# A change to a kernel

A Trainium2 kernel in raw Bass. Each change is traced through the code before it is run; then its result is given, and at the end why.

## The inputs

The reference program's inputs, by name, type and shape:

~~~text
x: float32 [4, 1024, 256]
ctx_1024: float32 [4, 154, 256]
g_xattn: float32 [1]
g_ffn: float32 [1]
L0_xattn_w_sim: float32 [768]
L0_xattn_b_sim: float32 [1]
L0_xattn_W_qv: float32 [1024, 256]
L0_xattn_b_qv: float32 [256]
L0_ffn_w_gate: float32 [768, 256]
L0_ffn_w_up: float32 [768, 256]
L0_ffn_w_down: float32 [256, 768]
~~~

## The kernel

This version passes the check below. Parts that the changes do not touch are left out, as marked.

~~~python
from contextlib import ExitStack
import concourse.bass as bass
from concourse import mybir
from concourse.alu_op_type import AluOpType as ALU
F32 = mybir.dt.float32
F32R = mybir.dt.float32r
F16 = mybir.dt.float16
BF16 = mybir.dt.bfloat16
I16 = mybir.dt.int16
U16 = mybir.dt.uint16
I32 = mybir.dt.int32
ACT = mybir.ActivationFunctionType
AX = mybir.AxisListType
RMAX = bass.bass_isa.ReduceOp.max
ds = bass.ds
P = 128
B, S, D = 4, 1024, 256
J = 154
JP = J // 2
FF = 768
KD = D // P
KF = FF // P
TOK = B * S
TB = S // P
NP = TB // 2
PT = 2 * P
HALF = TOK // 2
NU = 2 * KF
CH = 512
NC = TOK // CH
CD = 256
ND = TOK // CD
SLOTS = 4
QB = 32
NB = FF * D // P // QB
WE = FF * D // P
QMAX = 32767.0
EPS = 1e-12
LN_EPS = 1e-5
COLS = 320
W_SCALE = 2.0 ** 11
def build(nc, x, ctx, g_xattn, g_ffn, w_sim, b_sim, w_qv, b_qv, w_gate, w_up, w_down, out):
    x1_dram = nc.dram_tensor("x1_scratch", (TOK, D), F32, kind="Internal").ap()
    base = -(-nc.sbuf_base // 64) * 64
# ... lines 45 to 50 left out
    def place(where, name, shape, dt, size_of={F32: 4, F32R: 4, I32: 4, F16: 2, BF16: 2, I16: 2, U16: 2}):
        n = size_of[dt]
        for k in shape[1:]:
            n *= k
        at = where[0]
        where[0] += -(-n // 32) * 32
        assert where[0] <= where[1], (name, where)
        return nc.alloc_sbuf_tensor_at(name, shape, dt, offset=at)
# ... lines 59 to 62 left out
    r_wu = region(2 * KD * FF * 2)
# ... lines 64 to 66 left out
    def copy_of(r):
        return [r[0], r[1]]
    ident = place(r_own, "ident", [P, P], F32)
    cols = place(r_own, "cols", [P, COLS], F32)
    used = [0]
    def col(n=1):
        used[0] += n
        assert used[0] <= COLS
        return cols[:, used[0] - n:used[0]]
# ... lines 76 to 103 left out
    wv = place(a, "wv", [P, 4 * KD, D], F32)
# ... lines 105 to 117 left out
    cw = place(a, "cw", [JP, 3, 2, D], F32)
    a = copy_of(r_wd)
    cbi = place(a, "cbi", [P, 2, J], F32)
    cxT = place(a, "cxT", [P, KD, J], F32)
    row = place(a, "row", [1, D + 3], F32)
    w2b = place(a, "w2b", [P, KD, P], F32)
    wcol = place(a, "wcol", [P, 3 * KD], F32)
    a = copy_of(r_tmp)
    yb = place(a, "yb", [P, 2, 2, D], F32)
    sc = place(a, "sc", [P, 3, 2, J], F32)
    cp = place(a, "cp", [P, 2, KD, J], F32)
    diag = place(a, "diag", [P, P], F32)
    ones = place(a, "ones", [P, P], F32)
    st = place(a, "st", [P, 2, 6], F32)
    mv = col(4 * TB).rearrange("p (b t s) -> p b t s", b=2, s=2)
    vp, rstd, nmr = col(2 * TB), col(2 * TB), col(2 * TB)
# ... lines 134 to 137 left out
    eb = col(TB)
    ymx = col(B * NP)
    gmx, umx, pmx, omx = col(NU), col(NU), col(NU), col(NU)
    c_m1, c_ngm, c_es, c_rs, c_hc = col(), col(), col(), col(), col(KD)
    c_t2 = col(2)
    c_tx, c_tf = c_t2[:, 0:1], c_t2[:, 1:2]
    c_bs = col()
    c_sm, c_sa, c_pw, c_wt, c_dn = col(), col(), col(), col(), col(3)
    c_loc, c_all = col(5), col(5)
    c_sx, c_ix, c_kg, c_kgq, c_ku, c_kuq = (col() for _ in range(6))
# ... lines 148 to 150 left out
    ps = [nc.alloc_psum_tensor(f"ps{i}", [P, 4, 512], F32) for i in range(2)]
    hT_bank, s_bank, a_bank, y_bank = (ps[0][:, i, :] for i in range(4))
    m_bank, hq_bank = ps[1][:, 0, :], ps[1][:, 1, :]
    f_bank = [ps[1][:, 2, :], ps[1][:, 3, :]]
    x_v = x.rearrange("b (t p) d -> p (b t) d", p=P)
    ctx_v = ctx.rearrange("b (k p) d -> b p k d", p=JP)
    wqv_v = w_qv.rearrange("(k p) n -> p k n", p=P)
    wsim_v = w_sim.rearrange("(k p) -> p k", p=P)
    x1_v = x1_dram.rearrange("(t p) d -> p t d", p=P)
    out_v = out.rearrange("b (t p) d -> p (b t) d", p=P)
    with ExitStack() as stack:
        def sem(name):
            return stack.enter_context(nc.semaphore(name))
        x0_in = [sem(f"x0_in{i}") for i in range(NP)]
        xr_in = [sem(f"xr_in{i}") for i in range(1, B)]
        cx_in = [sem(f"cx_in{i}") for i in range(B)]
        small_in, wqv_in = sem("small_in"), sem("wqv_in")
        wffn_in = [sem(f"wffn_in{i}") for i in range(3)]
        x1_out = sem("x1_out")
        xo_in = [sem(f"xo_in{i}") for i in range(SLOTS)]
        out_out = [sem(f"out_out{i}") for i in range(SLOTS)]
        const_a, ident_rdy, mhalf_rdy, ones_rdy, rows_ps, tanh_rdy, bs_rdy, w2b_rdy = map(
            sem, ("const_a", "ident_rdy", "mhalf_rdy", "ones_rdy", "rows_ps", "tanh_rdy", "bs_rdy", "w2b_rdy"))
        bn_done, mv_done, vp_done, rstd_rdy, nmr_rdy, h_rdy = map(
            sem, ("bn_done", "mv_done", "vp_done", "rstd_rdy", "nmr_rdy", "h_rdy"))
        cxT_ps, cxT_rdy, cbi_ps, cbi_rdy, cp_rdy, cw_ps, cw_rdy = map(
            sem, ("cxT_ps", "cxT_rdy", "cbi_ps", "cbi_rdy", "cp_rdy", "cw_ps", "cw_rdy"))
        hT_ps, hT_rdy, sc_ps, nm_rdy, exp_rdy, ri_rdy, a_rdy = map(
            sem, ("hT_ps", "hT_rdy", "sc_ps", "nm_rdy", "exp_rdy", "ri_rdy", "a_rdy"))
        at_ps, aT_rdy, hq_ps, pr_rdy = map(sem, ("at_ps", "aT_rdy", "hq_ps", "pr_rdy"))
        m1_rdy, diag_rdy, m_ps, ngm_rdy, eb_rdy, hc_ps, crs_rdy, hc_rdy, we_rdy = map(
            sem, ("m1_rdy", "diag_rdy", "m_ps", "ngm_rdy", "eb_rdy", "hc_ps", "crs_rdy", "hc_rdy", "we_rdy"))
        f_ps, x1_rdy, bn2_done, mv2_done, vp2_done, rstd2_rdy, y_rdy, ym_done, yT_ps, yT_rdy = map(
            sem, ("f_ps", "x1_rdy", "bn2_done", "mv2_done", "vp2_done", "rstd2_rdy", "y_rdy", "ym_done", "yT_ps", "yT_rdy"))
        wchain, wall_rdy, wdiag_rdy, wm_ps, wri_rdy, wq_rdy, wqi_rdy, wqf_rdy, wn_rdy, wt_ps, wth_rdy, wt_rdy = map(
# ... lines 186 to 200 left out
        LAG = 7
        N = B * NP
        W_AT = [10, 14, 18]
        w_banks = [hT_bank, s_bank, a_bank]
        def w_part(m, q, low):
            if m == 2:
                return (wdh, wdl)[low][:, 2 * q:2 * q + 2, :].rearrange("p k n -> p (k n)")
            return ((wgh, wgl), (wuh, wul))[m][low][:, :, q * D:(q + 1) * D]
        def w_seen(m, q):
            return w_banks[q] if m == 2 else w_banks[q].rearrange("p (k n) -> p k n", k=KD)
        def place_of(n):
            return n // NP, n % NP, (n // NP) % 2
        def ge(eng, s, n):
            if not isinstance(n, int) or n > 0:
                eng.wait_ge(s, n)
# ... lines 216 to 254 left out
                sp.wait_ge(out_out[i], 16 * (ND // SLOTS))
        @block.gpsimd
        def _(pool):
            pool.memset(ident[:], 0.0).then_inc(const_a, 1)
            pool.memset(mhalf, -0.5).then_inc(mhalf_rdy, 1)
            pool.memset(ones[:], 1.0).then_inc(ones_rdy, 1)
            pool.wait_ge(const_a, 1)
            pool.affine_select(out=ident[:], in_=ident[:], compare_op=ALU.not_equal, fill=1.0, base=0,
                               pattern=[[-1, P]], channel_multiplier=1).then_inc(ident_rdy, 1)
            def row_std(i, b, lo, hi):
                pool.wait_ge(vp_done, i + 1)
                q = slice((b % 2) * TB + lo, (b % 2) * TB + hi)
                pool.tensor_tensor(rstd[:, q], vp[:, q], mhalf[:, 0:hi - lo], ALU.pow).then_inc(rstd_rdy, 1)
            def y_std(n):
                pool.wait_ge(vp2_done, n + 1)
                pool.tensor_tensor(rstd2, vp2, mhalf[:, 0:2], ALU.pow).then_inc(rstd2_rdy, 1)
            def weight_q(m, i):
                if i == 0:
                    pool.wait_ge(wri_rdy, m + 1)
                n = slice(i * NB // 2, (i + 1) * NB // 2)
                wm = wr[:, m, :].rearrange("p (n k) -> p n k", k=QB)[:, n, :]
                pool.tensor_tensor(wm, wm, wri[:, n].unsqueeze(2).broadcast_to([P, NB // 2, QB]), ALU.mult).then_inc(wq_rdy, 1)
            def weight_n(m):
                pool.wait_ge(wqf_rdy, m + 1)
                wm = wr[:, m, :].rearrange("p (n k) -> p n k", k=QB)
                pool.tensor_tensor(wm, wm, wsc[:].unsqueeze(2).broadcast_to([P, NB, QB]), ALU.mult).then_inc(wn_rdy, 1)
            pool.wait_ge(mhalf_rdy, 1)
            for s in range(NP):
                row_std(s, 0, 2 * s, 2 * s + 2)
            for m in range(N + LAG):
                if LAG <= m:
                    y_std(m - LAG)
                if m % NP == 2 and m // NP + 1 < B:
                    row_std(NP + m // NP, m // NP + 1, 0, TB)
                for i in range(3):
                    if m in (W_AT[i], W_AT[i] + 1):
                        weight_q(i, m - W_AT[i])
                    if m == W_AT[i] + 2:
                        weight_n(i)
            for n in range(1, 5):
                pool.wait_ge(loc_rdy, n)
                pool.partition_all_reduce(c_all[:, n:n + 1], c_loc[:, n:n + 1], P, RMAX).then_inc(all_rdy, 1)
        @block.tensor
        def _(pe):
            def turn_context(b):
                pe.wait_ge(cx_in[b], 16)
                ge(pe, hc_rdy, b - 1)
                for k in range(2):
                    for d in range(KD):
                        tr = pe.transpose(m_bank[:, d * J + k * JP:d * J + (k + 1) * JP],
                                          cx[0:JP, b % 2, k, d * P:(d + 1) * P], ident[0:JP, 0:JP])
                tr.then_inc(cxT_ps, 1)
            def context_bias(b):
                pe.wait_ge(cxT_rdy, b + 1)
                for d in range(KD):
                    mm = pe.matmul(m_bank[:, 0:J], w2b[:, d, :], cxT[:, d, :], start=(d == 0), stop=(d == KD - 1))
                mm.then_inc(cbi_ps, 1)
            def context_w(b):
                pe.wait_ge(cbi_rdy, b + 1)
                pe.wait_ge(wqv_in, 16)
                for k in range(2):
                    o_ = m_bank[0:JP, k * D:(k + 1) * D]
                    for d in range(KD):
                        pe.matmul(o_, cxT[:, d, k * JP:(k + 1) * JP], wv[:, KD + d, :], start=(d == 0), stop=False)
                    mm = pe.matmul(o_, ones[0:1, 0:JP], row[0:1, 0:D], start=False, stop=True)
                mm.then_inc(cw_ps, 1)
            def turn_h(n):
                b, s, par = place_of(n)
                pe.wait_ge(h_rdy, n + 1)
                ge(pe, hT_rdy, n)
                for d in range(KD):
                    for t in range(2):
                        tr = pe.transpose(hT_bank[:, d * PT + t * P:d * PT + (t + 1) * P],
                                          h[:, par, 2 * s + t, d * P:(d + 1) * P], ident[:])
                tr.then_inc(hT_ps, 1)
            def score(n):
                b, s, par = place_of(n)
                pe.wait_ge(hT_rdy, n + 1)
                pe.wait_ge(cp_rdy, b + 1)
                ge(pe, nm_rdy, n)
                for t in range(2):
                    q = slice(s * PT + t * P, s * PT + (t + 1) * P)
                    for d in range(KD):
                        mm = pe.matmul(s_bank[:, t * J:(t + 1) * J], hT[:, par, d, q], cp[:, par, d, :],
                                       start=d == 0, stop=d == KD - 1)
                mm.then_inc(sc_ps, 1)
            def turn_a(n):
                pe.wait_ge(a_rdy, n + 1)
# ... lines 343 to 348 left out
            def attend(n):
                b, s, par = place_of(n)
                pe.wait_ge(aT_rdy, n + 1)
                ge(pe, pr_rdy, n)
                q = slice(s * PT, (s + 1) * PT)
                for d in range(KD):
                    for k in range(2):
                        mm = pe.matmul(hq_bank[:, d * PT:(d + 1) * PT], cx[0:JP, par, k, d * P:(d + 1) * P],
                                       aT[0:JP, par, k, q], start=k == 0, stop=k == 1)
                mm.then_inc(hq_ps, 1)
            def project(n):
                b, s, par = place_of(n)
                pe.wait_ge(pr_rdy, n + 1)
                if s == 0:
                    pe.wait_ge(cw_rdy, b + 1)
                    pe.wait_ge(we_rdy, b + 1)
                ge(pe, x1_rdy, n - 1)
                for t in range(2):
                    q = slice(s * PT + t * P, s * PT + (t + 1) * P)
                    o_ = f_bank[n % 2][:, t * D:(t + 1) * D]
                    for k in range(2):
                        pe.matmul(o_, aT[0:JP, par, k, q], cw[0:JP, b % 3, k, :], start=k == 0, stop=False)
                    for d in range(KD):
                        pe.matmul(o_, prT[:, par, d, q], wv[:, 2 * KD + d, :], start=False, stop=False)
                    for d in range(KD):
                        mm = pe.matmul(o_, hT[:, par, d, q], we[:, par, d, :], start=False, stop=d == KD - 1)
                mm.then_inc(f_ps, 1)
            def turn_y(n):
                pe.wait_ge(y_rdy, n + 1)
# ... lines 378 to 383 left out
            def batch_max(b):
                pe.wait_ge(diag_rdy, b + 1)
                pe.wait_ge(cw_rdy, min(b + 2, B))
                pe.matmul(m_bank[:, 0:P], ones[:], diag[:], start=True, stop=True).then_inc(m_ps, 1)
            def batch_sum(b):
                par = b % 2
                if NP * (b + 1) + 2 in W_AT:
                    pe.wait_ge(wall_rdy, W_AT.index(NP * (b + 1) + 2) + 1)
                pe.wait_ge(ngm_rdy, b + 1)
                pe.wait_ge(eb_rdy, b + 1)
                for d in range(KD):
                    for t in range(TB):
                        pe.matmul(m_bank[:, d:d + 1], h[:, par, t, d * P:(d + 1) * P], eb[:, t:t + 1],
                                  start=(t == 0), stop=(t == TB - 1))
                pe.matmul(m_bank[:, KD:KD + 1], ones[:], c_es, start=True, stop=True).then_inc(hc_ps, 1)
            def weight_max(m):
                pe.wait_ge(wdiag_rdy, m + 1)
                pe.wait_ge(ngm_rdy, W_AT[m] // NP)
                pe.matmul(m_bank[:, 0:P], ones[:], diag[:], start=True, stop=True).then_inc(wm_ps, 1)
            def turn_w(m):
                pe.wait_ge(wn_rdy, m + 1)
                if m == 0:
                    pe.wait_ge(hT_rdy, N)
                    pe.wait_ge(nm_rdy, N)
                    pe.wait_ge(aT_rdy, N)
                for q in range(3):
                    if m >= 1:
                        pe.wait_ge(wt_rdy, 3 * (m - 1) + q + 1)
                    for i in range(2):
                        for k in range(2):
                            at = (2 * q + i) * D + k * P if m < 2 else k * FF + (2 * q + i) * P
                            to = k * D + i * P if m < 2 else i * D + k * P
                            tr = pe.transpose(w_banks[q][:, to:to + P], wr[:, m, at:at + P], ident[:])
                    tr.then_inc(wt_ps, 1)
            pe.wait_ge(ident_rdy, 1)
            pe.wait_ge(ones_rdy, 1)
            pe.wait_ge(small_in, 16 * 5)
            pe.matmul(m_bank[:, 0:3], ones[0:1, :], row[0:1, D:D + 3], start=True, stop=True).then_inc(rows_ps, 1)
            pe.wait_ge(tanh_rdy, 1)
            pe.wait_ge(bs_rdy, 1)
            turn_context(0)
            pe.wait_ge(w2b_rdy, KD)
            context_bias(0)
            for m in range(N + LAG + 1):
                b, s = m // NP, m % NP
                if s == 1 and 1 <= b <= B:
                    batch_max(b - 1)
                if LAG <= m < N + LAG:
                    project(m - LAG)
                if m < N:
                    turn_h(m)
                if 1 <= m <= N:
                    score(m - 1)
                if 2 <= m <= N + 1:
                    turn_a(m - 2)
                if 3 <= m <= N + 2:
                    attend(m - 3)
                if LAG < m:
                    turn_y(m - LAG - 1)
                if s == 2 and 1 <= b <= B:
                    batch_sum(b - 1)
                if s == 3 and b + 1 < B:
                    turn_context(b + 1)
                    context_bias(b + 1)
                if m == 1:
                    context_w(0)
                if s == 0 and 1 <= b < B:
                    context_w(b)
                if m + 1 in W_AT:
                    weight_max(W_AT.index(m + 1))
                if N + 3 <= m < N + 6:
                    turn_w(m - N - 3)
            pe.wait_ge(ydiag_rdy, 1)
            pe.wait_ge(hc_rdy, B)
            pe.matmul(m_bank[:, 0:P], ones[:], diag[:], start=True, stop=True).then_inc(ym_ps, 1)
            def hidden(wh, wl, done, passed):
                with pe.Fori(0, KF) as k:
# ... lines 461 to 500 left out
                    down(g * SLOTS + i, i % 2)
        @block.scalar
        def _(act):
            act.dma_start(row[0:1, 0:D], b_qv.rearrange("(a n) -> a n", a=1)).then_inc(small_in, 16)
            for n, s in enumerate((g_xattn, g_ffn, b_sim)):
                act.dma_start(row[0:1, D + n:D + n + 1], s.rearrange("(a n) -> a n", a=1)).then_inc(small_in, 16)
            act.dma_start(wcol[:], wsim_v, allow_slow_non_contiguous=True).then_inc(small_in, 16)
            act.preload_act_table(ACT.Exp)
            act.wait_ge(rows_ps, 1)
            act.activation(c_t2, m_bank[:, 0:2], ACT.Tanh).then_inc(tanh_rdy, 1)
            def norm_x(n):
                b, s, par = place_of(n)
                act.wait_ge(nmr_rdy, n + 1 if b == 0 else NP + b)
                ge(act, hc_ps, b - 1)
                for t in range(2 * s, 2 * s + 2):
                    c = par * TB + t
                    a_ = act.activation(h[:, par, t, :], xa[:, b * TB + t, :], ACT.Identity,
                                        bias=nmr[:, c:c + 1], scale=rstd[:, c:c + 1])
                a_.then_inc(h_rdy, 1)
            def turned_h(n):
                b, s, par = place_of(n)
                act.wait_ge(hT_ps, n + 1)
                ge(act, f_ps, n - 2 * NP + 1)
                act.activation(hT[:, par, :, s * PT:(s + 1) * PT], hT_bank.rearrange("p (d n) -> p d n", d=KD),
                               ACT.Copy).then_inc(hT_rdy, 1)
# ... lines 526 to 546 left out
            def turned_y(n):
                act.wait_ge(yT_ps, n + 1)
                act.activation(yT[:, :, n * PT:(n + 1) * PT], y_bank.rearrange("p (d n) -> p d n", d=KD),
                               ACT.Copy).then_inc(yT_rdy, 1)
            def turned_context(b):
                act.wait_ge(cxT_ps, b + 1)
                ge(act, cw_ps, b)
                act.activation(cxT[:], m_bank[:, 0:2 * J].rearrange("p (d j) -> p d j", d=KD), ACT.Copy).then_inc(cxT_rdy, 1)
            def context_k(b):
                act.wait_ge(cxT_rdy, b + 1)
                ge(act, sc_ps, NP * (b - 1))
                for d in range(KD):
                    a_ = act.activation(cp[:, b % 2, d, :], cxT[:, d, :], ACT.Identity, bias=wcol[:, d:d + 1],
                                        scale=wcol[:, 2 * KD + d:2 * KD + d + 1])
                a_.then_inc(cp_rdy, 1)
            def context_wv(b):
                act.wait_ge(cw_ps, b + 1)
                ge(act, f_ps, NP * (b - 2))
                act.activation(cw[0:JP, b % 3].rearrange("p k n -> p (k n)"), m_bank[0:JP, :], ACT.Copy).then_inc(cw_rdy, 1)
            def batch_exp(b):
                c = (b % 2) * TB
                act.wait_ge(ngm_rdy, b + 1)
                ge(act, hc_ps, b)
                act.activation(eb, nm[:, c:c + TB], ACT.Exp, bias=c_ngm, scale=-1.0, accum_out=c_es).then_inc(eb_rdy, 1)
            def weight_f(m):
                act.wait_ge(wqi_rdy, m + 1)
                act.activation(wr[:, m, :], wqi[:], ACT.Copy).then_inc(wqf_rdy, 1)
            def turned_w(m):
                for q in range(3):
                    act.wait_ge(wt_ps, 3 * m + q + 1)
                    act.activation(w_part(m, q, 0), w_seen(m, q), ACT.Copy).then_inc(wth_rdy, 1)
            act.wait_ge(small_in, 16 * 5)
            turned_context(0)
            context_k(0)
            norm_x(0)
            for m in range(N + LAG + 1):
                b, s = m // NP, m % NP
                if m < N:
                    turned_h(m)
                if m + 1 < N:
                    norm_x(m + 1)
# ... lines 588 to 594 left out
                if LAG < m:
                    turned_y(m - LAG - 1)
                if s == 3 and b + 1 < B:
                    turned_context(b + 1)
                    context_k(b + 1)
                if m == 1:
                    context_wv(0)
                if s == 0 and 1 <= b < B:
                    context_wv(b)
                if m - 2 in W_AT:
                    weight_f(W_AT.index(m - 2))
                if N + 3 <= m < N + 6:
                    turned_w(m - N - 3)
            act.wait_ge(scales, 1)
            for c in range(NC):
                ge(act, xq_rdy, c - 1)
                act.activation(xqi[:, c % 2], yT[:, :, c * CH:(c + 1) * CH], ACT.Copy, scale=c_ix).then_inc(xqi_rdy, 1)
            act.wait_ge(x1_out, 16 * B)
            with act.Fori(0, KF) as k:
# ... lines 614 to 673 left out
        def _(dve):
# ... lines 675 to 687 left out
            def row_eps(i, b, lo, hi):
                dve.wait_ge(mv_done, mvs[0])
                dve.tensor_scalar(vp[:, (b % 2) * TB + lo:(b % 2) * TB + hi], mv[:, b % 2, lo:hi, 1], LN_EPS, None,
                                  ALU.add).then_inc(vp_done, 1)
            def row_shift(i, b, lo, hi):
                q = slice((b % 2) * TB + lo, (b % 2) * TB + hi)
                dve.wait_ge(rstd_rdy, i + 1)
                dve.scalar_tensor_tensor(nmr[:, q], mv[:, b % 2, lo:hi, 0], -1.0, rstd[:, q], ALU.mult, ALU.mult).then_inc(nmr_rdy, 1)
            def context_bias(b):
                dve.wait_ge(cbi_ps, b + 1)
                dve.tensor_scalar(cbi[:, b % 2, :], m_bank[:, 0:J], c_bs, None, ALU.add).then_inc(cbi_rdy, 1)
            def scored(n):
                b, s, par = place_of(n)
                dve.wait_ge(sc_ps, n + 1)
                if s == 0:
                    dve.wait_ge(cbi_rdy, b + 1)
                ge(dve, at_ps, n - 2)
                for t in range(2):
                    c = par * TB + 2 * s + t
                    i_ = dve.tensor_tensor_reduce(sc[:, n % 3, t, :], s_bank[:, t * J:(t + 1) * J], cbi[:, par, :], -1.0,
                                                  3.4e38, ALU.add, ALU.min, nm[:, c:c + 1])
                i_.then_inc(nm_rdy, 1)
            def normed(n):
                b, s, par = place_of(n)
                c = par * TB + 2 * s
                dve.wait_ge(exp_rdy, n + 1)
                dve.reciprocal(ri[:, c:c + 2], rs[:, c:c + 2]).then_inc(ri_rdy, 1)
# ... lines 715 to 745 left out
            def max_y(n):
                dve.wait_ge(y_rdy, n + 1)
                dve.tensor_reduce(ymx[:, n:n + 1], yb[:, n % 2].rearrange("p t d -> p (t d)"), AX.X, ALU.max,
                                  apply_absolute_value=True).then_inc(ym_done, 1)
            def batch_max(b):
                c = (b % 2) * TB
                dve.wait_ge(nm_rdy, b * NP + NP)
                dve.tensor_reduce(c_m1, nm[:, c:c + TB], AX.X, ALU.min).then_inc(m1_rdy, 1)
                dve.wait_ge(m1_rdy, b + 1)
                dve.tensor_scalar(diag[:], ident[:], c_m1, None, ALU.mult).then_inc(diag_rdy, 1)
            def batch_shift(b):
                dve.wait_ge(m_ps, b + 1)
                dve.tensor_reduce(c_ngm, m_bank[:, 0:P], AX.X, ALU.min).then_inc(ngm_rdy, 1)
            def summary(b):
                dve.wait_ge(hc_ps, b + 1)
                dve.reciprocal(c_rs, m_bank[:, KD:KD + 1]).then_inc(crs_rdy, 1)
                dve.wait_ge(crs_rdy, b + 1)
                dve.tensor_scalar(c_hc, m_bank[:, 0:KD], c_rs, None, ALU.mult).then_inc(hc_rdy, 1)
                dve.wait_ge(hc_rdy, b + 1)
                ge(dve, f_ps, NP * (b - 1))
                for d in range(KD):
                    i_ = dve.scalar_tensor_tensor(we[:, b % 2, d, :], wv[:, 3 * KD + d, :], c_hc[:, d:d + 1], wv[:, d, :],
                                                  ALU.mult, ALU.add)
                i_.then_inc(we_rdy, 1)
            WL = 6
            def wlink(m, i, ins):
                ins.then_inc(wchain, 1)
                dve.wait_ge(wchain, m * WL + i + 1)
            def weight_scales(m):
                dve.wait_ge(wffn_in[m], 16)
                wlink(m, 0, dve.tensor_reduce(wsc[:], wr[:, m, :].rearrange("p (n k) -> p n k", k=QB),
                                              AX.X, ALU.max, apply_absolute_value=True))
                wlink(m, 1, dve.tensor_scalar(wsc[:], wsc[:], 1.0 / 7.0, EPS, ALU.mult, ALU.max))
                wlink(m, 2, dve.tensor_reduce(c_sm, wsc[:], AX.X, ALU.max))
                dve.tensor_scalar(diag[:], ident[:], c_sm, None, ALU.mult).then_inc(wdiag_rdy, 1)
                dve.reciprocal(wri[:], wsc[:]).then_inc(wri_rdy, 1)
            def weight_unit(m):
                dve.wait_ge(wm_ps, m + 1)
                dve.tensor_reduce(c_sa, m_bank[:, 0:P], AX.X, ALU.max).then_inc(wall_rdy, 1)
                dve.wait_ge(wall_rdy, m + 1)
                wlink(m, 3, dve.tensor_scalar(c_pw.bitcast(I32), c_sa.bitcast(I32), 0x7F800000, None, ALU.bitwise_and))
                wlink(m, 4, dve.reciprocal(c_wt, c_pw))
                dve.tensor_scalar(c_dn[:, m:m + 1], c_pw, 1.0 / W_SCALE, None, ALU.mult)
                wlink(m, 5, dve.tensor_scalar(wsc[:], wsc[:], c_wt, W_SCALE, ALU.mult, ALU.mult))
            def weight_values(m):
                dve.wait_ge(wq_rdy, 2 * m + 2)
                dve.tensor_scalar(wqi[:], wr[:, m, :], 7.0, -8.0, ALU.min, ALU.max).then_inc(wqi_rdy, 1)
            def weight_parts(m):
                for q in range(3):
                    dve.wait_ge(wth_rdy, 3 * m + q + 1)
                    dve.tensor_tensor(w_part(m, q, 1), w_seen(m, q), w_part(m, q, 0), ALU.subtract).then_inc(wt_rdy, 1)
            bn, mvs = [0], [0]
            dve.wait_ge(ones_rdy, 1)
            dve.wait_ge(small_in, 80)
            for d in range(KD):
                dve.tensor_scalar(w2b[:, d, :], ones[:], wcol[:, KD + d:KD + d + 1], None, ALU.mult).then_inc(w2b_rdy, 1)
            dve.wait_ge(tanh_rdy, 1)
            dve.tensor_copy(c_bs, m_bank[:, 2:3]).then_inc(bs_rdy, 1)
            for s in range(NP):
                dve.wait_ge(x0_in[s], 16)
                stats(s, 0, 2 * s, 2 * s + 2)
                row_eps(s, 0, 2 * s, 2 * s + 2)
                if s == 0:
                    dve.wait_ge(tanh_rdy, 1)
                    dve.wait_ge(bs_rdy, 1)
                    context_bias(0)
                row_shift(s, 0, 2 * s, 2 * s + 2)
            for m in range(N + LAG):
                b, s = m // NP, m % NP
                more = b + 1 < B
                if LAG <= m:
                    residual(m - LAG)
                if s == 1 and 1 <= b <= B:
                    batch_shift(b - 1)
                if m in W_AT:
                    weight_unit(W_AT.index(m))
                if 1 <= m <= N:
                    scored(m - 1)
                if s == 2 and 1 <= b <= B:
                    summary(b - 1)
                if s == 0 and 1 <= b <= B:
                    batch_max(b - 1)
                if LAG <= m:
                    norm_x1(m - LAG)
                if 1 <= m <= N:
                    normed(m - 1)
                if 3 <= m <= N + 2:
                    attended(m - 3)
                if LAG <= m:
                    max_y(m - LAG)
                if more and s < 3:
                    if s == 0:
                        dve.wait_ge(xr_in[b], 16)
                    stats(NP + b, b + 1, 3 * s, min(3 * s + 3, TB))
                if more and s == 2:
                    row_eps(NP + b, b + 1, 0, TB)
                    row_shift(NP + b, b + 1, 0, TB)
                if more and s == 3:
                    context_bias(b + 1)
                for i in range(3):
                    if m == W_AT[i] - 1:
                        weight_scales(i)
                    if m == W_AT[i] + 1:
                        weight_values(i)
# ... lines 850 to 982 left out
_INS = ["x", "ctx_1024", "g_xattn", "g_ffn", "L0_xattn_w_sim", "L0_xattn_b_sim", "L0_xattn_W_qv", "L0_xattn_b_qv",
        "L0_ffn_w_gate", "L0_ffn_w_up", "L0_ffn_w_down"]
def kernel(**inputs):
# ... lines 986 to 990 left out
    for name in _INS:
        v = _np.ascontiguousarray(inputs[name])
        arrays[f"in_{name}"] = v
        args.append(nc.dram_tensor(f"in_{name}", v.shape, mybir.dt.from_np(v.dtype), kind="ExternalInput").ap())
    out = nc.dram_tensor("out_dram", (B, S, D), F32, kind="ExternalOutput").ap()
# ... lines 996 to 999 left out
~~~

## The check

Each version is built for the chip and then run in the instruction-level simulator with its race detector on. The run must end, and the outputs must be finite and agree with the reference within bounds. A version can fail by a data race, a semaphore race, a deadlock, NaN or inf, wrong values, a read of memory that it has not written, or a refusal by the build. The simulator fills memory that was never written with NaN and refuses most reads of bytes that still belong to an earlier tile.

## Change 1, to the kernel above

~~~diff
--- before.py
+++ after.py
@@ -122,11 +122,15 @@
     row = place(a, "row", [1, D + 3], F32)
     w2b = place(a, "w2b", [P, KD, P], F32)
     wcol = place(a, "wcol", [P, 3 * KD], F32)
+    wrow = place(a, "wrow", [3 * KD, P], F32)
+    bqb = place(a, "bqb", [P, D], F32)
+    hrow = place(copy_of(r_wu), "hrow", [1, D], F32)
     a = copy_of(r_tmp)
     yb = place(a, "yb", [P, 2, 2, D], F32)
     sc = place(a, "sc", [P, 3, 2, J], F32)
     cp = place(a, "cp", [P, 2, KD, J], F32)
     diag = place(a, "diag", [P, P], F32)
+    wdiag = place(a, "wdiag", [P, P], F32)
     ones = place(a, "ones", [P, P], F32)
     st = place(a, "st", [P, 2, 6], F32)
     mv = col(4 * TB).rearrange("p (b t s) -> p b t s", b=2, s=2)
@@ -141,7 +145,8 @@
     c_m1, c_ngm, c_es, c_rs, c_hc = col(), col(), col(), col(), col(KD)
     c_t2 = col(2)
     c_tx, c_tf = c_t2[:, 0:1], c_t2[:, 1:2]
-    c_bs = col()
+    c_g3, c_pid = col(3), col()
+    c_bs = c_g3[:, 2:3]
     c_sm, c_sa, c_pw, c_wt, c_dn = col(), col(), col(), col(), col(3)
     c_loc, c_all = col(5), col(5)
     c_sx, c_ix, c_kg, c_kgq, c_ku, c_kuq = (col() for _ in range(6))
@@ -155,7 +160,7 @@
     x_v = x.rearrange("b (t p) d -> p (b t) d", p=P)
     ctx_v = ctx.rearrange("b (k p) d -> b p k d", p=JP)
     wqv_v = w_qv.rearrange("(k p) n -> p k n", p=P)
-    wsim_v = w_sim.rearrange("(k p) -> p k", p=P)
+    wsim_v = w_sim.rearrange("(k p) -> k p", p=P)
     x1_v = x1_dram.rearrange("(t p) d -> p t d", p=P)
     out_v = out.rearrange("b (t p) d -> p (b t) d", p=P)
     with ExitStack() as stack:
@@ -164,13 +169,14 @@
         x0_in = [sem(f"x0_in{i}") for i in range(NP)]
         xr_in = [sem(f"xr_in{i}") for i in range(1, B)]
         cx_in = [sem(f"cx_in{i}") for i in range(B)]
-        small_in, wqv_in = sem("small_in"), sem("wqv_in")
+        small_in, wsim_in, wqv_in = sem("small_in"), sem("wsim_in"), sem("wqv_in")
         wffn_in = [sem(f"wffn_in{i}") for i in range(3)]
         x1_out = sem("x1_out")
         xo_in = [sem(f"xo_in{i}") for i in range(SLOTS)]
         out_out = [sem(f"out_out{i}") for i in range(SLOTS)]
-        const_a, ident_rdy, mhalf_rdy, ones_rdy, rows_ps, tanh_rdy, bs_rdy, w2b_rdy = map(
-            sem, ("const_a", "ident_rdy", "mhalf_rdy", "ones_rdy", "rows_ps", "tanh_rdy", "bs_rdy", "w2b_rdy"))
+        iota_rdy, pid_ps, pid_rdy, ident_rdy, mhalf_rdy, ones_rdy, rows_ps, tanh_rdy, bs_rdy, w2b_rdy = map(
+            sem, ("iota_rdy", "pid_ps", "pid_rdy", "ident_rdy", "mhalf_rdy", "ones_rdy", "rows_ps", "tanh_rdy", "bs_rdy", "w2b_rdy"))
+        wcol_ps, wcol_rdy, bqb_rdy = map(sem, ("wcol_ps", "wcol_rdy", "bqb_rdy"))
         bn_done, mv_done, vp_done, rstd_rdy, nmr_rdy, h_rdy = map(
             sem, ("bn_done", "mv_done", "vp_done", "rstd_rdy", "nmr_rdy", "h_rdy"))
         cxT_ps, cxT_rdy, cbi_ps, cbi_rdy, cp_rdy, cw_ps, cw_rdy = map(
@@ -178,8 +184,8 @@
         hT_ps, hT_rdy, sc_ps, nm_rdy, exp_rdy, ri_rdy, a_rdy = map(
             sem, ("hT_ps", "hT_rdy", "sc_ps", "nm_rdy", "exp_rdy", "ri_rdy", "a_rdy"))
         at_ps, aT_rdy, hq_ps, pr_rdy = map(sem, ("at_ps", "aT_rdy", "hq_ps", "pr_rdy"))
-        m1_rdy, diag_rdy, m_ps, ngm_rdy, eb_rdy, hc_ps, crs_rdy, hc_rdy, we_rdy = map(
-            sem, ("m1_rdy", "diag_rdy", "m_ps", "ngm_rdy", "eb_rdy", "hc_ps", "crs_rdy", "hc_rdy", "we_rdy"))
+        m1_rdy, diag_rdy, m_ps, ngm_rdy, eb_rdy, hrow_ps, hrow_rdy, hc_ps, crs_rdy, hc_rdy, we_rdy = map(
+            sem, ("m1_rdy", "diag_rdy", "m_ps", "ngm_rdy", "eb_rdy", "hrow_ps", "hrow_rdy", "hc_ps", "crs_rdy", "hc_rdy", "we_rdy"))
         f_ps, x1_rdy, bn2_done, mv2_done, vp2_done, rstd2_rdy, y_rdy, ym_done, yT_ps, yT_rdy = map(
             sem, ("f_ps", "x1_rdy", "bn2_done", "mv2_done", "vp2_done", "rstd2_rdy", "y_rdy", "ym_done", "yT_ps", "yT_rdy"))
         wchain, wall_rdy, wdiag_rdy, wm_ps, wri_rdy, wq_rdy, wqi_rdy, wqf_rdy, wn_rdy, wt_ps, wth_rdy, wt_rdy = map(
@@ -201,6 +207,7 @@
         LAG = 7
         N = B * NP
         W_AT = [10, 14, 18]
+        HC = P + D
         w_banks = [hT_bank, s_bank, a_bank]
         def w_part(m, q, low):
             if m == 2:
@@ -255,12 +262,7 @@
                 sp.wait_ge(out_out[i], 16 * (ND // SLOTS))
         @block.gpsimd
         def _(pool):
-            pool.memset(ident[:], 0.0).then_inc(const_a, 1)
             pool.memset(mhalf, -0.5).then_inc(mhalf_rdy, 1)
-            pool.memset(ones[:], 1.0).then_inc(ones_rdy, 1)
-            pool.wait_ge(const_a, 1)
-            pool.affine_select(out=ident[:], in_=ident[:], compare_op=ALU.not_equal, fill=1.0, base=0,
-                               pattern=[[-1, P]], channel_multiplier=1).then_inc(ident_rdy, 1)
             def row_std(i, b, lo, hi):
                 pool.wait_ge(vp_done, i + 1)
                 q = slice((b % 2) * TB + lo, (b % 2) * TB + hi)
@@ -287,9 +289,9 @@
                 if m % NP == 2 and m // NP + 1 < B:
                     row_std(NP + m // NP, m // NP + 1, 0, TB)
                 for i in range(3):
-                    if m in (W_AT[i], W_AT[i] + 1):
-                        weight_q(i, m - W_AT[i])
-                    if m == W_AT[i] + 2:
+                    if m in (W_AT[i] - 1, W_AT[i]):
+                        weight_q(i, m - W_AT[i] + 1)
+                    if m == W_AT[i] + 1:
                         weight_n(i)
             for n in range(1, 5):
                 pool.wait_ge(loc_rdy, n)
@@ -299,6 +301,7 @@
             def turn_context(b):
                 pe.wait_ge(cx_in[b], 16)
                 ge(pe, hc_rdy, b - 1)
+                ge(pe, cw_rdy, b)
                 for k in range(2):
                     for d in range(KD):
                         tr = pe.transpose(m_bank[:, d * J + k * JP:d * J + (k + 1) * JP],
@@ -313,10 +316,9 @@
                 pe.wait_ge(cbi_rdy, b + 1)
                 pe.wait_ge(wqv_in, 16)
                 for k in range(2):
-                    o_ = m_bank[0:JP, k * D:(k + 1) * D]
                     for d in range(KD):
-                        pe.matmul(o_, cxT[:, d, k * JP:(k + 1) * JP], wv[:, KD + d, :], start=(d == 0), stop=False)
-                    mm = pe.matmul(o_, ones[0:1, 0:JP], row[0:1, 0:D], start=False, stop=True)
+                        mm = pe.matmul(m_bank[0:JP, k * D:(k + 1) * D], cxT[:, d, k * JP:(k + 1) * JP], wv[:, KD + d, :],
+                                       start=(d == 0), stop=(d == KD - 1))
                 mm.then_inc(cw_ps, 1)
             def turn_h(n):
                 b, s, par = place_of(n)
@@ -332,6 +334,8 @@
                 pe.wait_ge(hT_rdy, n + 1)
                 pe.wait_ge(cp_rdy, b + 1)
                 ge(pe, nm_rdy, n)
+                if n in W_AT:
+                    pe.wait_ge(wall_rdy, W_AT.index(n) + 1)
                 for t in range(2):
                     q = slice(s * PT + t * P, s * PT + (t + 1) * P)
                     for d in range(KD):
@@ -356,8 +360,10 @@
                         mm = pe.matmul(hq_bank[:, d * PT:(d + 1) * PT], cx[0:JP, par, k, d * P:(d + 1) * P],
                                        aT[0:JP, par, k, q], start=k == 0, stop=k == 1)
                 mm.then_inc(hq_ps, 1)
-            def project(n):
-                b, s, par = place_of(n)
+            def project(n, summed=None):
+                b, s, par = place_of(n)
+                if summed is not None:
+                    pe.wait_ge(eb_rdy, summed + 1)
                 pe.wait_ge(pr_rdy, n + 1)
                 if s == 0:
                     pe.wait_ge(cw_rdy, b + 1)
@@ -368,8 +374,12 @@
                     o_ = f_bank[n % 2][:, t * D:(t + 1) * D]
                     for k in range(2):
                         pe.matmul(o_, aT[0:JP, par, k, q], cw[0:JP, b % 3, k, :], start=k == 0, stop=False)
+                        if summed is not None:
+                            row_sum(summed, 4 * t + k)
                     for d in range(KD):
                         pe.matmul(o_, prT[:, par, d, q], wv[:, 2 * KD + d, :], start=False, stop=False)
+                        if summed is not None:
+                            row_sum(summed, 4 * t + 2 + d)
                     for d in range(KD):
                         mm = pe.matmul(o_, hT[:, par, d, q], we[:, par, d, :], start=False, stop=d == KD - 1)
                 mm.then_inc(f_ps, 1)
@@ -385,26 +395,24 @@
                 pe.wait_ge(diag_rdy, b + 1)
                 pe.wait_ge(cw_rdy, min(b + 2, B))
                 pe.matmul(m_bank[:, 0:P], ones[:], diag[:], start=True, stop=True).then_inc(m_ps, 1)
-            def batch_sum(b):
-                par = b % 2
-                if NP * (b + 1) + 2 in W_AT:
-                    pe.wait_ge(wall_rdy, W_AT.index(NP * (b + 1) + 2) + 1)
-                pe.wait_ge(ngm_rdy, b + 1)
-                pe.wait_ge(eb_rdy, b + 1)
+            def row_sum(b, t):
+                mm = pe.matmul(m_bank[0:1, P:P + D], eb[:, t:t + 1], h[:, b % 2, t, :], start=(t == 0), stop=(t == TB - 1))
+                if t == TB - 1:
+                    mm.then_inc(hrow_ps, 1)
+            def batch_cols(b):
+                pe.wait_ge(hrow_rdy, b + 1)
                 for d in range(KD):
-                    for t in range(TB):
-                        pe.matmul(m_bank[:, d:d + 1], h[:, par, t, d * P:(d + 1) * P], eb[:, t:t + 1],
-                                  start=(t == 0), stop=(t == TB - 1))
-                pe.matmul(m_bank[:, KD:KD + 1], ones[:], c_es, start=True, stop=True).then_inc(hc_ps, 1)
+                    pe.matmul(m_bank[:, HC + d:HC + d + 1], hrow[0:1, d * P:(d + 1) * P], ones[0:1, 0:1], start=True, stop=True)
+                pe.matmul(m_bank[:, HC + KD:HC + KD + 1], ones[:], c_es, start=True, stop=True).then_inc(hc_ps, 1)
             def weight_max(m):
                 pe.wait_ge(wdiag_rdy, m + 1)
-                pe.wait_ge(ngm_rdy, W_AT[m] // NP)
-                pe.matmul(m_bank[:, 0:P], ones[:], diag[:], start=True, stop=True).then_inc(wm_ps, 1)
+                pe.wait_ge(nm_rdy, min(W_AT[m] - 1, N))
+                pe.matmul(s_bank[:, 3 * P:4 * P], ones[:], wdiag[:], start=True, stop=True).then_inc(wm_ps, 1)
             def turn_w(m):
                 pe.wait_ge(wn_rdy, m + 1)
                 if m == 0:
                     pe.wait_ge(hT_rdy, N)
-                    pe.wait_ge(nm_rdy, N)
+                    pe.wait_ge(wall_rdy, 3)
                     pe.wait_ge(aT_rdy, N)
                 for q in range(3):
                     if m >= 1:
@@ -415,42 +423,52 @@
                             to = k * D + i * P if m < 2 else i * D + k * P
                             tr = pe.transpose(w_banks[q][:, to:to + P], wr[:, m, at:at + P], ident[:])
                     tr.then_inc(wt_ps, 1)
+            pe.wait_ge(iota_rdy, 1)
+            pe.matmul(hq_bank[:, 0:1], diag[0:1, :], ones[0:1, 0:1], start=True, stop=True).then_inc(pid_ps, 1)
             pe.wait_ge(ident_rdy, 1)
-            pe.wait_ge(ones_rdy, 1)
-            pe.wait_ge(small_in, 16 * 5)
-            pe.matmul(m_bank[:, 0:3], ones[0:1, :], row[0:1, D:D + 3], start=True, stop=True).then_inc(rows_ps, 1)
-            pe.wait_ge(tanh_rdy, 1)
-            pe.wait_ge(bs_rdy, 1)
+            pe.wait_ge(wsim_in, 16)
+            pe.transpose(f_bank[0][:, 0:3 * KD], wrow[:], ident[0:3 * KD, 0:3 * KD]).then_inc(wcol_ps, 1)
+            pe.wait_ge(small_in, 16 * 4)
+            pe.matmul(f_bank[1][:, 0:D], ones[0:1, :], row[0:1, 0:D], start=True, stop=True)
+            pe.matmul(f_bank[1][:, D:D + 3], ones[0:1, :], row[0:1, D:D + 3], start=True, stop=True).then_inc(rows_ps, 1)
             turn_context(0)
             pe.wait_ge(w2b_rdy, KD)
             context_bias(0)
             for m in range(N + LAG + 1):
                 b, s = m // NP, m % NP
+                if LAG <= m < N + LAG:
+                    project(m - LAG, b - 1 if s == 2 and 1 <= b <= B else None)
                 if s == 1 and 1 <= b <= B:
                     batch_max(b - 1)
-                if LAG <= m < N + LAG:
-                    project(m - LAG)
                 if m < N:
                     turn_h(m)
                 if 1 <= m <= N:
                     score(m - 1)
+                if m in W_AT:
+                    weight_max(W_AT.index(m))
+                if s == 2 and 1 <= b <= B:
+                    if m < LAG:
+                        pe.wait_ge(eb_rdy, b)
+                        for t in range(TB):
+                            row_sum(b - 1, t)
                 if 2 <= m <= N + 1:
                     turn_a(m - 2)
+                if s == 2 and 1 <= b <= B and m >= LAG:
+                    batch_cols(b - 1)
                 if 3 <= m <= N + 2:
                     attend(m - 3)
+                if s == 2 and 1 <= b <= B and m < LAG:
+                    batch_cols(b - 1)
                 if LAG < m:
                     turn_y(m - LAG - 1)
-                if s == 2 and 1 <= b <= B:
-                    batch_sum(b - 1)
+                if s == 2 and b + 1 < B:
+                    turn_context(b + 1)
                 if s == 3 and b + 1 < B:
-                    turn_context(b + 1)
                     context_bias(b + 1)
                 if m == 1:
                     context_w(0)
                 if s == 0 and 1 <= b < B:
                     context_w(b)
-                if m + 1 in W_AT:
-                    weight_max(W_AT.index(m + 1))
                 if N + 3 <= m < N + 6:
                     turn_w(m - N - 3)
             pe.wait_ge(ydiag_rdy, 1)
@@ -501,17 +519,17 @@
                     down(g * SLOTS + i, i % 2)
         @block.scalar
         def _(act):
+            act.dma_start(wrow[:], wsim_v).then_inc(wsim_in, 16)
             act.dma_start(row[0:1, 0:D], b_qv.rearrange("(a n) -> a n", a=1)).then_inc(small_in, 16)
             for n, s in enumerate((g_xattn, g_ffn, b_sim)):
                 act.dma_start(row[0:1, D + n:D + n + 1], s.rearrange("(a n) -> a n", a=1)).then_inc(small_in, 16)
-            act.dma_start(wcol[:], wsim_v, allow_slow_non_contiguous=True).then_inc(small_in, 16)
             act.preload_act_table(ACT.Exp)
-            act.wait_ge(rows_ps, 1)
-            act.activation(c_t2, m_bank[:, 0:2], ACT.Tanh).then_inc(tanh_rdy, 1)
+            act.wait_ge(bs_rdy, 1)
+            act.activation(c_t2, c_g3[:, 0:2], ACT.Tanh).then_inc(tanh_rdy, 1)
             def norm_x(n):
                 b, s, par = place_of(n)
                 act.wait_ge(nmr_rdy, n + 1 if b == 0 else NP + b)
-                ge(act, hc_ps, b - 1)
+                ge(act, hrow_ps, b - 1)
                 for t in range(2 * s, 2 * s + 2):
                     c = par * TB + t
                     a_ = act.activation(h[:, par, t, :], xa[:, b * TB + t, :], ACT.Identity,
@@ -559,10 +577,6 @@
                     a_ = act.activation(cp[:, b % 2, d, :], cxT[:, d, :], ACT.Identity, bias=wcol[:, d:d + 1],
                                         scale=wcol[:, 2 * KD + d:2 * KD + d + 1])
                 a_.then_inc(cp_rdy, 1)
-            def context_wv(b):
-                act.wait_ge(cw_ps, b + 1)
-                ge(act, f_ps, NP * (b - 2))
-                act.activation(cw[0:JP, b % 3].rearrange("p k n -> p (k n)"), m_bank[0:JP, :], ACT.Copy).then_inc(cw_rdy, 1)
             def batch_exp(b):
                 c = (b % 2) * TB
                 act.wait_ge(ngm_rdy, b + 1)
@@ -575,12 +589,14 @@
                 for q in range(3):
                     act.wait_ge(wt_ps, 3 * m + q + 1)
                     act.activation(w_part(m, q, 0), w_seen(m, q), ACT.Copy).then_inc(wth_rdy, 1)
-            act.wait_ge(small_in, 16 * 5)
             turned_context(0)
+            act.wait_ge(wcol_rdy, 1)
             context_k(0)
             norm_x(0)
             for m in range(N + LAG + 1):
                 b, s = m // NP, m % NP
+                if s == 3 and b + 1 < B:
+                    turned_context(b + 1)
                 if m < N:
                     turned_h(m)
                 if m + 1 < N:
@@ -595,14 +611,9 @@
                 if LAG < m:
                     turned_y(m - LAG - 1)
                 if s == 3 and b + 1 < B:
-                    turned_context(b + 1)
                     context_k(b + 1)
-                if m == 1:
-                    context_wv(0)
-                if s == 0 and 1 <= b < B:
-                    context_wv(b)
-                if m - 2 in W_AT:
-                    weight_f(W_AT.index(m - 2))
+                if m - 1 in W_AT:
+                    weight_f(W_AT.index(m - 1))
                 if N + 3 <= m < N + 6:
                     turned_w(m - N - 3)
             act.wait_ge(scales, 1)
@@ -696,6 +707,11 @@
             def context_bias(b):
                 dve.wait_ge(cbi_ps, b + 1)
                 dve.tensor_scalar(cbi[:, b % 2, :], m_bank[:, 0:J], c_bs, None, ALU.add).then_inc(cbi_rdy, 1)
+            def context_wv(b):
+                dve.wait_ge(cw_ps, b + 1)
+                ge(dve, f_ps, NP * (b - 2))
+                dve.tensor_tensor(cw[0:JP, b % 3], m_bank[0:JP, :].rearrange("p (k n) -> p k n", k=2),
+                                  bqb[0:JP, :].unsqueeze(1).broadcast_to([JP, 2, D]), ALU.add).then_inc(cw_rdy, 1)
             def scored(n):
                 b, s, par = place_of(n)
                 dve.wait_ge(sc_ps, n + 1)
@@ -756,11 +772,14 @@
             def batch_shift(b):
                 dve.wait_ge(m_ps, b + 1)
                 dve.tensor_reduce(c_ngm, m_bank[:, 0:P], AX.X, ALU.min).then_inc(ngm_rdy, 1)
+            def row_copy(b):
+                dve.wait_ge(hrow_ps, b + 1)
+                dve.tensor_copy(hrow[:], m_bank[0:1, P:P + D]).then_inc(hrow_rdy, 1)
             def summary(b):
                 dve.wait_ge(hc_ps, b + 1)
-                dve.reciprocal(c_rs, m_bank[:, KD:KD + 1]).then_inc(crs_rdy, 1)
+                dve.reciprocal(c_rs, m_bank[:, HC + KD:HC + KD + 1]).then_inc(crs_rdy, 1)
                 dve.wait_ge(crs_rdy, b + 1)
-                dve.tensor_scalar(c_hc, m_bank[:, 0:KD], c_rs, None, ALU.mult).then_inc(hc_rdy, 1)
+                dve.tensor_scalar(c_hc, m_bank[:, HC:HC + KD], c_rs, None, ALU.mult).then_inc(hc_rdy, 1)
                 dve.wait_ge(hc_rdy, b + 1)
                 ge(dve, f_ps, NP * (b - 1))
                 for d in range(KD):
@@ -773,15 +792,16 @@
                 dve.wait_ge(wchain, m * WL + i + 1)
             def weight_scales(m):
                 dve.wait_ge(wffn_in[m], 16)
+                ge(dve, wn_rdy, m)
                 wlink(m, 0, dve.tensor_reduce(wsc[:], wr[:, m, :].rearrange("p (n k) -> p n k", k=QB),
                                               AX.X, ALU.max, apply_absolute_value=True))
                 wlink(m, 1, dve.tensor_scalar(wsc[:], wsc[:], 1.0 / 7.0, EPS, ALU.mult, ALU.max))
                 wlink(m, 2, dve.tensor_reduce(c_sm, wsc[:], AX.X, ALU.max))
-                dve.tensor_scalar(diag[:], ident[:], c_sm, None, ALU.mult).then_inc(wdiag_rdy, 1)
+                dve.tensor_scalar(wdiag[:], ident[:], c_sm, None, ALU.mult).then_inc(wdiag_rdy, 1)
                 dve.reciprocal(wri[:], wsc[:]).then_inc(wri_rdy, 1)
             def weight_unit(m):
                 dve.wait_ge(wm_ps, m + 1)
-                dve.tensor_reduce(c_sa, m_bank[:, 0:P], AX.X, ALU.max).then_inc(wall_rdy, 1)
+                dve.tensor_reduce(c_sa, s_bank[:, 3 * P:4 * P], AX.X, ALU.max).then_inc(wall_rdy, 1)
                 dve.wait_ge(wall_rdy, m + 1)
                 wlink(m, 3, dve.tensor_scalar(c_pw.bitcast(I32), c_sa.bitcast(I32), 0x7F800000, None, ALU.bitwise_and))
                 wlink(m, 4, dve.reciprocal(c_wt, c_pw))
@@ -795,34 +815,59 @@
                     dve.wait_ge(wth_rdy, 3 * m + q + 1)
                     dve.tensor_tensor(w_part(m, q, 1), w_seen(m, q), w_part(m, q, 0), ALU.subtract).then_inc(wt_rdy, 1)
             bn, mvs = [0], [0]
-            dve.wait_ge(ones_rdy, 1)
-            dve.wait_ge(small_in, 80)
+            dve.memset(ones[:], 1.0).then_inc(ones_rdy, 1)
+            dve.memset(diag[:, 0:1], 0.0).then_inc(ones_rdy, 1)
+            for i in range(7):
+                dve.wait_ge(ones_rdy, 2 + i)
+                dve.tensor_scalar(diag[:, 1 << i:2 << i], diag[:, 0:1 << i], float(1 << i), None,
+                                  ALU.add).then_inc(ones_rdy if i < 6 else iota_rdy, 1)
+            dve.wait_ge(pid_ps, 1)
+            dve.tensor_copy(c_pid, hq_bank[:, 0:1]).then_inc(pid_rdy, 1)
+            dve.wait_ge(pid_rdy, 1)
+            dve.tensor_scalar(ident[:], diag[:], c_pid, None, ALU.is_equal).then_inc(ident_rdy, 1)
+            dve.wait_ge(wcol_ps, 1)
+            dve.tensor_copy(wcol[:], f_bank[0][:, 0:3 * KD]).then_inc(wcol_rdy, 1)
+            dve.wait_ge(wcol_rdy, 1)
             for d in range(KD):
                 dve.tensor_scalar(w2b[:, d, :], ones[:], wcol[:, KD + d:KD + d + 1], None, ALU.mult).then_inc(w2b_rdy, 1)
-            dve.wait_ge(tanh_rdy, 1)
-            dve.tensor_copy(c_bs, m_bank[:, 2:3]).then_inc(bs_rdy, 1)
             for s in range(NP):
                 dve.wait_ge(x0_in[s], 16)
                 stats(s, 0, 2 * s, 2 * s + 2)
                 row_eps(s, 0, 2 * s, 2 * s + 2)
                 if s == 0:
-                    dve.wait_ge(tanh_rdy, 1)
+                    dve.wait_ge(rows_ps, 1)
+                    dve.tensor_copy(c_g3, f_bank[1][:, D:D + 3]).then_inc(bs_rdy, 1)
+                row_shift(s, 0, 2 * s, 2 * s + 2)
+                if s == 0:
                     dve.wait_ge(bs_rdy, 1)
                     context_bias(0)
-                row_shift(s, 0, 2 * s, 2 * s + 2)
+                    dve.tensor_copy(bqb[:], f_bank[1][:, 0:D]).then_inc(bqb_rdy, 1)
+                    dve.wait_ge(bqb_rdy, 1)
+                    dve.wait_ge(tanh_rdy, 1)
             for m in range(N + LAG):
                 b, s = m // NP, m % NP
                 more = b + 1 < B
+                if m == 2:
+                    context_wv(0)
+                if s == 1 and 1 <= b < B:
+                    context_wv(b)
+                if s == 0 and 1 <= b < B:
+                    context_bias(b)
+                if s == 2 and 1 <= b <= B and m >= LAG:
+                    row_copy(b - 1)
                 if LAG <= m:
                     residual(m - LAG)
                 if s == 1 and 1 <= b <= B:
                     batch_shift(b - 1)
+                if 1 <= m <= N:
+                    scored(m - 1)
                 if m in W_AT:
                     weight_unit(W_AT.index(m))
-                if 1 <= m <= N:
-                    scored(m - 1)
                 if s == 2 and 1 <= b <= B:
-                    summary(b - 1)
+                    if m < LAG:
+                        row_copy(b - 1)
+                    else:
+                        summary(b - 1)
                 if s == 0 and 1 <= b <= B:
                     batch_max(b - 1)
                 if LAG <= m:
@@ -831,6 +876,8 @@
                     normed(m - 1)
                 if 3 <= m <= N + 2:
                     attended(m - 3)
+                if s == 2 and 1 <= b <= B and m < LAG:
+                    summary(b - 1)
                 if LAG <= m:
                     max_y(m - LAG)
                 if more and s < 3:
@@ -840,10 +887,8 @@
                 if more and s == 2:
                     row_eps(NP + b, b + 1, 0, TB)
                     row_shift(NP + b, b + 1, 0, TB)
-                if more and s == 3:
-                    context_bias(b + 1)
                 for i in range(3):
-                    if m == W_AT[i] - 1:
+                    if m == W_AT[i] - 2:
                         weight_scales(i)
                     if m == W_AT[i] + 1:
                         weight_values(i)
~~~

### Trace

1. Hunks in order.
- New `wrow`, `bqb` (r_wd), `hrow` (copy of r_wu), `wdiag` (r_tmp); columns `c_g3`, `c_pid`; `c_bs` inside `c_g3`.
- `wsim_v` as [6,128]; new semaphores; `HC = 384`.
- Pool: constants removed; `weight_q(i)` at W-1, W; `weight_n(i)` at W+1 (W = `W_AT[i]`).
- PE: `turn_context` waits `cw_rdy`; `score` waits `wall_rdy`; `row_sum`, `batch_cols` in `m_bank`; `weight_max` into `s_bank[:, 384:512]`; prologue in `hq_bank`, `f_bank`; loop reordered.
- ACT: `wrow` DMA, Tanh from `c_g3`, `norm_x` waits `hrow_ps`, `turned_context` at the top of s==3, `weight_f` at W+1.
- DVE: `context_wv`, `row_copy`, iota and `ident`, `weight_scales` at W-2 waiting `wn_rdy`, `context_bias(b)` at s==0.

Constants: NP=4, N=16, LAG=7, W_AT = 10, 14, 18. Partly or wholly left out: `region`, `residual`, `attended`, `normed`, `norm_x1`, `turn_a`, `stats`, the SP block, the middle of the ACT loop.

2. Prologue. `ones_rdy` reaches 2 after both memsets, and trips i=0..5 raise it to 8; trip 6 waits 8 and raises `iota_rdy`. `diag` rows hold 0..127. The matmul of `diag[0:1, :]` against `ones[0:1, 0:1]` gives the partition index; `is_equal` builds `ident`. `small_in` has four DMAs, and PE waits 64. `c_g3` is written behind `rows_ps` and read behind `bs_rdy`; `bqb` is read after `bqb_rdy`. `project(0)` and `project(1)` reuse `f_bank` after `cw_rdy` ≥ 1, which DVE raises after these copies. `diag` is next written by `batch_max`, after `pid_ps` was seen. The prologue is ordered.

3. Weight chain: can it lock? For i=0: DVE `weight_scales(0)` ends m=8. Pool `weight_q(0,0)` at m=9 needs `wri_rdy` 1, `weight_q(0,1)` at m=10. Pool m=11 runs `y_std(4)`, needing `vp2_done` 5 (DVE, step m=11 work), then `weight_n(0)`, needing `wqf_rdy` 1. DVE `weight_values(0)` ends m=11 needing `wq_rdy` 2. ACT `weight_f(0)` at m=11 needs `wqi_rdy` 1. DVE `weight_scales(1)` ends m=12 waiting `wn_rdy` 1. ACT m=11 precedes this with `turned_context(3)`, `norm_x(12)` (`nmr_rdy` 7 from DVE m=10, `hrow_ps` 2 from PE m=10) and `context_k(3)`. None of them needs DVE beyond m=11, so no cycle shows. For i=2: scales at 16, q at 17 and 18, n at 19, `turn_w(0)` at 19.

4. Does `weight_n(m)` read `wsc` after the last rescale in `weight_unit(m)`? `wlink(m, 5, ...)` waits for completion at m=W, then `wqi_rdy`, `wqf_rdy` follow at W+1. The rewrite in `weight_scales(m+1)` is behind `ge(dve, wn_rdy, m)`. `wri` is rewritten after `wq_rdy` was seen in `weight_values`. `wchain` order stays 0,1,2 at W-2, then 3,4,5 at W. Both hazards are covered.

5. `s_bank`. At m=10 PE issues `score(9)`, then `weight_max(0)`, waiting `nm_rdy` ≥ `min(10-1, 16)` = 9. That value means `scored(8)` is done. `scored(9)` starts on `sc_ps` 10, raised by `score(9)` itself, and reads `s_bank[:, 0:308]` on all 128 partitions. `weight_max(0)` has both waits already met: `score(9)` passed `nm_rdy` 9, and `wdiag_rdy` came at DVE m=8. So the matmul into `s_bank[:, 384:512]` is ordered only behind `scored(8)`, and nothing orders it against `scored(9)`.

6. Is the disjoint column range enough? The Trainium skill, "PSUM — Partial Sum Buffer", states that two engines in the same bank and quadrant collide even at different addresses, and that guards go by bank and quadrant. `s_bank` is `ps[0][:, 1, :]`, one 512-column bank, and both accesses cover all four quadrants. Another edge was sought: `scored(9)` also waits `at_ps` ≥ 7, long passed, and has no wait on `wm_ps`; `weight_unit` with its `wm_ps` wait now comes after `scored(m - 1)`. PE places nothing between `score(9)` and `weight_max(0)`. The needed count is 10; the code has 9. The same holds at m=14: `nm_rdy` 13 against `scored(13)`, which raises 14. At m=18 the wait is `min(17, 16)` = 16, covering all. This is an unordered PE write against a DVE read in one bank, first at m=10.

7. The read side of that bank: `weight_unit(0)` reads behind `wm_ps` 1, and `score(10)` at m=11 waits `wall_rdy` 1. `turn_w(0)` waits `wall_rdy` 3, which follows `scored(15)` through `weight_max(2)`. These are ordered.

8. `m_bank` before m=10, to see whether something is met earlier.
- `turn_context(0)` → `cxT_rdy` → `context_bias(0)` → `cbi_rdy` → `context_w(0)` at m=1.
- `turn_context(1)` at m=2 waits `cw_rdy` 1 (DVE top of m=2). ACT m=3 reads; PE `context_bias(1)` at m=3; DVE top of m=4 reads; `context_w(1)` ends PE m=4; DVE top of m=5 reads.
- PE `batch_max(0)` at m=5 waits `cw_rdy` 2 and `diag_rdy` 1; `batch_shift(0)` reads.
- `row_sum(0, ·)` at m=6 waits `eb_rdy` 1, behind `ngm_rdy` 1. `row_copy(0)` reads behind `hrow_ps`; `batch_cols(0)` waits `hrow_rdy`; `summary(0)` waits `hc_ps`; `turn_context(2)` waits `hc_rdy` 1.
Every hand-over has a wait.

9. Deadlock at m=6? DVE `row_copy(0)` follows `scored(5)` and needs only PE's row sums, which precede `turn_a(4)`. `summary(0)` follows `attended(3)`; PE issues `attend(3)` then `batch_cols(0)`. PE `project(0)` at m=7 needs `we_rdy` 1 from that summary. ACT at m=7 starts with `turned_context(2)`, needing PE's end of m=6, which needs DVE m=6. At m=10 DVE `row_copy(1)` needs `project(3, 1)`, which needs `eb_rdy` 2, `pr_rdy` 4, `x1_rdy` 2 from earlier steps; the position of `batch_exp` in ACT's loop is left out. `summary(1)` needs `batch_cols(1)`, after `weight_max(0)` and `turn_a(8)` (`a_rdy` 9, from step 9). The printed waits form no cycle.

10. Accumulation. `row_sum` indices in `project` run 0,1,2,3 then 4..7 in order, `start` at 0. The interleaved groups sit in `f_bank` and `m_bank`, different banks. `batch_cols` uses single-matmul groups at columns 384..386, clear of 128..383. The bias now added in `context_wv` matches the removed matmul.

11. `h` reuse: `norm_x` waits `hrow_ps` ≥ b-1, and the last `row_sum` carries the increment; the Trainium skill, "TensorE: Matmul & The Clock Gate", states matmuls complete in program order. `eb` and `c_es` keep the `hc_ps` wait.

12. `hrow` aliases r_wu. Its last read is `batch_cols(3)` at m=18; the up weights are written by `turned_w(1)` behind `wt_ps` from PE m=20. What else lives early in r_wu is in left-out lines. Space grows by 512 bytes in r_tmp and about 1.5 KiB in r_wd; region limits are left out, so no total is formed.

13. Weighing. The `s_bank` conflict of steps 5 and 6 stands on every schedule: no semaphore path links `weight_max(0)` and `scored(9)`, and both become ready as `score(9)` ends. No printed line yields an earlier fault; a space refusal or an alias clash on `hrow` is only possible. The columns are disjoint, so the remaining chance of a pass rests on a detector that compares bytes alone. The forecast is a data race as a PSUM bank conflict at m=10.

Verdict before the run: it fails with a data race (chance of passing: 22 in 100).

### Result

The version failed with a data race.

~~~text
PsumBankConflict: PSUM bank conflict (core 0): DVE READ(ps0) and the earlier PE WRITE(ps0) both use PSUM bank 1, partitions 0-31, and nothing orders them: the earlier instruction is PE instruction #256 and engine DVE is only synchronized with PE instructions through #255.
Prior Instruction I-690 :  PE Matmult wait:S[nm_rdy]>=9 out=[dt.float32@ps0_set+896:[[2048, 128], [1, 128]]] in=[dt.float32@wdiag_97_set:[[128, 128], [1, 128]], dt.float32@ones_98_set:[[128, 128], [1, 128]]] start_tensor_calc=True stop_tensor_calc=True tile_size=(128, 128) tile_position=(0, 0)  update:S[wm_ps]++1
Current Instruction I-2705 : DVE TENSOR_TENSOR_REDUCE_ADD_MIN wait:S[at_ps]>=7 out=[dt.float32@sc_94_set:[[924, 128], [1, 154]], dt.float32@cols_50_set+98:[[320, 128], [1, 1]]] in=[dt.float32@ps0_set+512:[[2048, 128], [1, 154]], dt.float32@cbi_85_set:[[308, 128], [1, 154]], 340000000000000000000000000000000000000, -1] isa_opcode=174 verify=True op_name=TENSOR_TENSOR_REDUCE_ADD_MIN rd1_en=True subdim=0 shape=CustomDveShape.TTSS imm2=0.0 row=1 perf_max=0 stateful=False 
~~~

## Trying a fix

Steps 5 and 6 found this fault. I-690 is `weight_max(0)` waiting `nm_rdy` >= 9; I-2705 is in `scored(9)`, waiting `at_ps` >= 7, in bank 1 of `ps0`. The repair supplies `nm_rdy` >= 10, and 14 for `weight_max(1)`; the cap keeps 16 for `weight_max(2)`.

~~~diff
--- before.py
+++ after.py
@@ -407,5 +407,5 @@
             def weight_max(m):
                 pe.wait_ge(wdiag_rdy, m + 1)
-                pe.wait_ge(nm_rdy, min(W_AT[m] - 1, N))
+                pe.wait_ge(nm_rdy, min(W_AT[m], N))
                 pe.matmul(s_bank[:, 3 * P:4 * P], ones[:], wdiag[:], start=True, stop=True).then_inc(wm_ps, 1)
             def turn_w(m):
~~~

The counts become 10, 14 and 16, so each `weight_max` follows the last read of `s_bank` by `scored`. DVE runs `scored(m - 1)` before `weight_unit`, and `scored(9)` needs only `score(9)` and earlier PE work, so the printed waits form no cycle. Space and semaphore totals stay as they were. The risk left is a second fault that the first one hid, most likely what `hrow` shares in `r_wu` or an order in left-out lines. Chance of passing: 87 in 100.

The patched version passed the check.

The run confirms that count 10 at m=10 and 14 at m=14 order the write behind the read; no chip ran it. This cures the fault. PE gives up any overlap of `scored(9)` and `scored(13)` with `weight_max` and what PE issues after it, such as `turn_a(8)`. A wait on `wm_ps` in `scored` is another place, untested. At m=18 the count was already 16. The forecast's risk over `hrow` and left-out lines was a guess; no fault showed.

## Why change 1 failed

The rule stands in the message and in the Trainium skill, "PSUM — Partial Sum Buffer": two engines in one bank and quadrant must be ordered even on disjoint columns. Before the change this matmul went to `m_bank`, which `scored` does not read.

A chip would be harmed whenever the two accesses overlap: that page gives `PSUM_COLLISION`, status 1004, and mostly wrong data for the colliding read.

The trace in hindsight. Steps 5 and 6 decided it, and they hold.

The result settles step 13's doubt: the detector goes by bank and partitions, so disjoint columns did not save the version. The message names only the pair at m=10; the patched line covers the repeat at m=14 as well. Step 12's space doubt closes in the build and its `hrow` doubt in the simulator, since the patched version keeps those allocations and passed.

Steps 3 and 9 rested on left-out lines (`norm_x1`, `normed`, the middle of ACT's loop), and step 12 on `region`. The pass shows no deadlock there.

To carry over. When a matmul output is moved into spare columns of a PSUM bank that another engine reads or writes in the same quadrants, check it against that engine's next access there as well as the previous one. A write that TensorE issues after the matmul whose increment releases the reader is unordered with that read unless a further wait links them.
